# A change to a kernel

A Trainium2 kernel in raw Bass. Each change is traced through the code before it is run; then its result is given, and at the end why.

## The inputs

From the reference program:

~~~python
kernel_name = 'mk_cond_seq_d2_seqx_r8_58cd03'
~~~

The reference program's inputs, by name, type and shape:

~~~text
x: float32 [2, 512, 128]
cond_1024: float32 [2, 128]
L0_cond_ln1_g: float32 [128]
L0_cond_ln1_b: float32 [128]
L0_cond_ln2_g: float32 [128]
L0_cond_ln2_b: float32 [128]
L0_cond_ada_w: float32 [128, 768]
L0_cond_ada_b: float32 [768]
L0_cond_grid_wq: float32 [128, 128]
L0_cond_grid_wk: float32 [128, 128]
L0_cond_grid_wv: float32 [128, 128]
L0_cond_grid_wo: float32 [128, 128]
L0_cond_reg_wq: float32 [128, 128]
L0_cond_reg_wk: float32 [128, 128]
L0_cond_reg_wv: float32 [128, 128]
L0_cond_reg_wo: float32 [128, 128]
L0_cond_ent_wq: float32 [128, 128]
L0_cond_ent_wk: float32 [128, 128]
L0_cond_ent_wv: float32 [128, 128]
L0_cond_ent_wo: float32 [128, 128]
L0_cond_sem_wq: float32 [128, 128]
L0_cond_sem_wk: float32 [128, 128]
L0_cond_sem_wv: float32 [128, 128]
L0_cond_sem_wo: float32 [128, 128]
L0_cond_fus_wg: float32 [512, 4]
L0_cond_fus_bg: float32 [4]
L0_cond_fus_wo: float32 [128, 128]
L0_cond_ffn_w1: float32 [128, 512]
L0_cond_ffn_w2: float32 [512, 128]
L0_cond_ffn_w3: float32 [128, 512]
L1_cond_norm_g: float32 [128]
L1_cond_norm_b: float32 [128]
L1_cond_Wq: float32 [128, 128]
L1_cond_bq: float32 [128]
L1_cond_Wk: float32 [128, 128]
L1_cond_bk: float32 [128]
L1_cond_Wv: float32 [128, 128]
L1_cond_bv: float32 [128]
L1_cond_emb_W: float32 [128, 256]
L1_cond_emb_b: float32 [256]
L1_cond_sn_g: float32 [128]
L1_cond_sn_b: float32 [128]
L1_cond_out_W: float32 [128, 128]
L1_cond_out_b: float32 [128]
~~~

## The kernel

This version passes the check below. Parts that the changes do not touch are left out, as marked.

~~~python
from contextlib import ExitStack
import concourse.bass as bass
from concourse import mybir
F32 = mybir.dt.float32
BF16 = mybir.dt.bfloat16
ALU = mybir.AluOpType
ACT = mybir.ActivationFunctionType
AX = mybir.AxisListType
P = 128
B, S, D = 2, 512, 128
T = B * S
NT = T // P
QT = S // P
H, DH = 16, 8
G = 4
NG = H // G
F = 512
FT = F // P
SCALE = 1.0 / DH ** 0.5
TERMS = 6
DATA = TERMS * DH
MROW = 64
OUTS = 16 * 2 * 3
ROWS = MROW + 3 * G
STEPS = 2 * B * NG
VW = 32
LOOPED = STEPS // 4 - 1
C_GAIN, C_BIAS, C_NG, C_NB, C_BK, C_COND, C_ADA, C_END = 0, 3, 6, 7, 8, 9, 11, 17
A_W, A_GW, A_ID, A_HM, A_LM, A_END = 17, 17 + 768, 17 + 1024, 17 + 1152, 17 + 1280, 17 + 1304
R_G, R_BQ, R_BV, R_OB, R_COND, R_FB, R_END = 0, 256, 384, 512, 640, 896, 900
W_WO, W_FWO, W_FWG, W_W1, W_W3, W_W2, W_QV, W_K, W_OUT, W_END = (
    0, 512, 640, 656, 1168, 1680, 2192, 2448, 2576, 2704)
def program(nc, x, pk_a, pk_b, pk_c, rows, cst_bf, stk_c, stk_o, out):
    ctx = ExitStack()
    with ctx:
        def sb(name, shape, dt=F32):
            return ctx.enter_context(nc.sbuf_tensor(name, shape, dt))
        def sem(name):
            return ctx.enter_context(nc.semaphore(name))
        qk_dram = [[nc.dram_tensor(f"qk_{t}{s}", [B * NG, G, DH, TERMS, S], BF16).ap() for s in "kq"] for t in "gs"]
        v_dram = [nc.dram_tensor(f"v_{t}", [B * NG, P, QT * G * VW], F32).ap() for t in "gs"]
        x_sb = sb("x_sb", [P, NT, D])
        pa = sb("pa", [P, A_END])
        wb = sb("wb", [P, 1536])
        wc = sb("wc", [P, W_END])
# ... lines 46 to 49 left out
        nxs = sb("nxs", [P, B, S])
        v32 = sb("v32", [P, 2, B, NG, QT, G * VW])
        vb = sb("vb", [P, 4, QT, G * VW])
# ... lines 53 to 59 left out
        mprt = sb("mprt", [P, 2, QT, 3, G], BF16)
# ... lines 61 to 71 left out
        gr = sb("gr", [P, B, 2 * D])
        ls = sb("ls", [P, 5 * NT * H])
        lsm = sb("lsm", [P, 2, NT * H])
        wop = sb("wop", [P, B, 4, D + 4])
        a_buf = parts_mem[:, :, :, :, :].rearrange("p a b c d -> p (a b c d)")[:, 0:8192].bitcast(F32) \
            .rearrange("p (n g s) -> p n g s", n=2, g=G)
        kvf = kv[:, :, :, :, :].rearrange("p a b c d -> p (a b c d)")
        resid = [kvf[:, 0:1024], kvf[:, 1024:2048]]
        xh1 = kvf[:, 2048:3072].rearrange("p (t d) -> p t d", t=NT)
        v32f = v32[:, :, :, :, :, :].rearrange("p a b c d e -> p (a b c d e)")
        prod = v32f[:, 0:5120]
        o_loc = v32f[:, 5120:7168].rearrange("p (a t d) -> p a t d", a=2, t=NT)
        woT_sb = oev[:, :].rearrange("p (i c) -> p i c", i=4)
        ident = pa[:, A_ID:A_ID + P]
        hmask = pa[:, A_HM:A_HM + P]
        lmask = pa[:, A_LM:A_LM + 3 * NT]
        ident_b, diag_b = cb[:, 0:P], cb[:, P:2 * P]
        ps = ctx.enter_context(nc.psum_tensor("ps", [P, 8, 512], F32))
        LOCAL_BANKS = (2, 4, 5, 6)
        def bank(i):
            return ps[:, i, :]
        names = """x_in pa_in wb_in wo_in wc_in rw_in cst_in grid0_out sem0_out grid1_out sem1_out v_out out_done
          dve_chain act_chain gp_chain tanh_c siluT silb_ready ada_mm gr_mm ga_ready gr_ready var1 rstd1 xh1_ready xT1
          nx_ready nxs_ready pads qk_mm part1 resid1 part2 part3 tok_mm tok_act ones_set
          primed s_ready s_max split_step m_split mt_ready mt_evac st_ready st_free a_free o_evac ot_ready o_norm o_rec
          loc_scores loc_soft loc_exp loc_sum loc_norm loc_out
          woT woT_sb fold_mm fold_sb oT oT_sb p_mm logits gate_exp x1_done
          var2 rstd2 xh2_ready xT2 nx2 h_mm h_tanh h_v u_ready y_mm x2_done
          var3 rstd3 xh3_ready xT3 nx3 qv_mm k_mm q_max qv_ready q_exp q_ready k_max k_exp kt_mm kt_sb ctx_mm ctx_sb qT qT_sb
          yl_mm var4 rstd4 xh4_ready xT4 h4 h4_tanh u4 z_mm o_ready gb_ready""".split()
        sm = {n: sem(n) for n in names}
        load_done = [sem(f"load_done{u}") for u in range(4)]
        v_done = [sem(f"v_done{u}") for u in range(4)]
        m_done = [sem(f"m_done{u}") for u in range(4)]
        def chainer(eng, s):
            count = [0]
            def link(ins):
                count[0] += 1
                ins.then_inc(s, 1)
                eng.wait_ge(s, count[0])
            return link
# ... lines 113 to 116 left out
        def _(sp):
            sp.dma_start(x_sb[:, :, :], x.rearrange("b (t p) d -> p (b t) d", p=P)).then_inc(sm["x_in"], 16)
            sp.dma_start(pa[:, :], pk_a).then_inc(sm["pa_in"], 16)
            sp.dma_start(wb[:, :], pk_b).then_inc(sm["wb_in"], 16)
            stk_r = stk[:, :, :, :, :].rearrange("r a b c d -> r (a b c d)")
            sp.dma_start(stk_r[DATA:MROW, :], stk_c).then_inc(sm["cst_in"], 16)
            sp.dma_start(stk_r[MROW:ROWS, :], stk_o).then_inc(sm["cst_in"], 16)
            sp.dma_start(cb[:, :], cst_bf).then_inc(sm["cst_in"], 16)
            sp.dma_start(rw[:, :], rows).then_inc(sm["rw_in"], 16)
            def parts_out(ty, b):
                for side in range(2):
                    sp.wait_ge(sm["part3"], 2 * ty + side + 1)
                    dst = qk_dram[ty][side].rearrange("(b g) h d j q -> b (g h d) j q", b=B)[b]
                    for j0, n, first in ((0, 3, 0), (3, 2, 1 - side), (5, 1, 2 - 2 * side)):
                        own = n if side else 1
                        src = parts_mem[:, 2 * ty + side, first:first + own, b, :]
                        sp.dma_start(dst[:, j0:j0 + n, :], src if side else src.broadcast_to([P, n, S])) \
                            .then_inc(qk_out[ty][b], 16)
            def v_to_dram():
                sp.wait_ge(sm["tok_act"], 3 * NT)
                sp.wait_ge(sm["ones_set"], 1)
                for ty in range(2):
                    for bb in range(B):
                        dst = v_dram[ty].rearrange("(b g) p c -> b p g c", b=B)[bb]
                        src = v32[:, ty, bb].rearrange("p g k c -> p g (k c)")
                        sp.dma_start(dst, src).then_inc(sm["v_out"], 16)
            def load_v(u, bg):
                sp.dma_start(vb[:, u, :, :].rearrange("p k c -> p (k c)"),
                             v_dram[u % 2][bass.ds(bg, 1)].rearrange("o p c -> (o p) c")).then_inc(v_done[u], 16)
            def load(u, bg):
                for side in range(2):
                    src = qk_dram[u % 2][side].rearrange("n h d j q -> n (d j) h q")
                    sp.dma_start(stk[0:DATA, u, side, :, :], src[bass.ds(bg, 1)].rearrange("o r h q -> (o r) h q")) \
                        .then_inc(load_done[u], 16)
                sp.dma_start(stk[MROW:ROWS, u, 1, :, :].rearrange("r h q -> r (h q)"), stk_o[:, G * S:2 * G * S]) \
                    .then_inc(load_done[u], 16)
            def max_rows(step, u):
                sp.wait_ge(sm["mt_evac"], step + 1)
                sp.dma_start(stk[MROW:ROWS, u, 1, :, :],
                             mrow[:, u % 2, :].unsqueeze(1).broadcast_to([3 * G, G, S])).then_inc(m_done[u], 16)
            for ty in range(2):
                parts_out(ty, 0)
# ... lines 159 to 161 left out
            v_to_dram()
            sp.dma_start(wc[:, 0:W_W1], pk_c[:, 0:W_W1]).then_inc(sm["wo_in"], 16)
            for u in range(2, 4):
                load(u, 1)
# ... lines 166 to 171 left out
            for b in range(2):
                sp.wait_ge(qk_out[b][1], OUTS)
            sp.dma_start(wc[:, W_W1:W_END], pk_c[:, W_W1:W_END]).then_inc(sm["wc_in"], 16)
            def steps(it, last):
                for u in range(4):
                    n = 4 * it + u
                    if not (last and u == 3):
                        max_rows(n + 1, (u + 1) % 4)
                    if not last:
                        sp.wait_ge(sm["a_free"], 2 + 4 * (n + 1))
                        load(u, 2 * (it + 1) + u // 2)
                        load_v(u, 2 * (it + 1) + u // 2)
# ... lines 184 to 192 left out
        def _(gp):
# ... lines 194 to 198 left out
            def inv_std(k, eps, t0, t1, var, ready):
                gp.wait_ge(*var)
                link(gp.tensor_scalar(rstd[:, k, t0:t1], mv[:, k, t0:t1, 1], eps, None, ALU.add))
                gp.tensor_tensor(rstd[:, k, t0:t1], rstd[:, k, t0:t1], mhalf[:, t0:t1], ALU.pow).then_inc(ready, 1)
            inv_std(0, 1e-6, 0, NT, (sm["var1"], 1), sm["rstd1"])
            gp.wait_ge(sm["nx_ready"], 2)
            for par in range(2):
                gp.tensor_copy(nxs[:, :, par::2], nxb[:, :, 1 - par::2]).then_inc(sm["nxs_ready"], 1)
            gp.wait_ge(sm["tok_act"], 6 * NT)
            gp.wait_ge(sm["v_out"], 16 * 2 * B)
            pv = prod.rearrange("p (n t d) -> p n t d", n=5, t=NT)
# ... lines 210 to 214 left out
            link(gp.tensor_tensor(pg[:, :, 0:2], pg[:, :, 0:2], pg[:, :, 2:4], ALU.add))
            gp.tensor_tensor(ls[:, :].unsqueeze(2), pg[:, :, 0:1], pg[:, :, 1:2], ALU.add).then_inc(sm["loc_scores"], 1)
            gp.wait_ge(sm["loc_norm"], 1)
            for n in range(5):
# ... lines 219 to 252 left out
        gbs = ql[:, 1].rearrange("p t d -> p (t d)")
        def max_evac(act, step, par):
            act.wait_ge(sm["mt_ready"], step + 1)
            act.activation(mrow[:, par, :], bank(7)[0:3 * G, 0:S // 2].bitcast(BF16), ACT.Copy).then_inc(sm["mt_evac"], 1)
        def gate_exp(act, t):
            act.wait_ge(sm["logits"], t + 1)
            act.activation(gate[:, t, 4:8], gate[:, t, 0:4], ACT.Exp, bias=gate[:, t, 8:9],
                           accum_out=gate[:, t, 9:10]).then_inc(sm["gate_exp"], 1)
        @block.scalar
        def _(act):
            link = chainer(act, sm["act_chain"])
            act.sem_inc(sm["st_free"], 2)
# ... lines 265 to 272 left out
            for n in range(4):
                act.wait_ge(sm["qk_mm"], n + 1)
                src = ps[:, 4 + 2 * (n % 2):6 + 2 * (n % 2), :]
                act.activation(parts_mem[:, n, 0], src, ACT.Copy, scale=SCALE if n % 2 else 1.0).then_inc(sm["part1"], 1)
                act.wait_ge(sm["resid1"], n + 1)
                act.activation(parts_mem[:, n, 1], resid[n % 2].rearrange("p (b s) -> p b s", b=B), ACT.Copy) \
                    .then_inc(sm["part2"], 1)
            act.wait_ge(sm["ones_set"], 1)
            for t in range(NT):
                act.wait_ge(sm["tok_mm"], t + 1)
                bk = bank(4 + t % 4)
                act.activation(ql[:, :, t, :], bk[:, 0:256].rearrange("p (a d) -> p a d", a=2), ACT.Copy, scale=SCALE) \
                    .then_inc(sm["tok_act"], 1)
                for ty in range(2):
                    dst = v32[:, ty, t // QT, :, t % QT, :].rearrange("p g (h c) -> p g h c", h=G)[:, :, :, 0:DH]
                    src = bk[:, 256 + P * ty:384 + P * ty].rearrange("p (g h c) -> p g h c", g=NG, h=G)
                    act.activation(dst, src, ACT.Copy).then_inc(sm["tok_act"], 1)
            act.wait_ge(sm["part3"], 4)
            for j in range(3 * NT):
                act.wait_ge(sm["tok_mm"], NT + j + 1)
                src = bank(LOCAL_BANKS[j % 4])
                if j % 3 < 2:
                    dst = kv[:, 1 - j % 3:4 - j % 3:2, :, j // 3, :]
                    act.activation(dst, src.rearrange("p (n a d) -> p n a d", n=2, a=2), ACT.Copy).then_inc(sm["tok_act"], 1)
                else:
                    act.activation(kv[:, 4, :, j // 3, :], src[:, 0:256].rearrange("p (a d) -> p a d", a=2), ACT.Copy) \
                        .then_inc(sm["tok_act"], 1)
                if j == 3 * NT // 2 - 1:
                    max_evac(act, 0, 0)
            act.wait_ge(sm["woT"], 1)
            act.activation(woT_sb, bank(7).rearrange("p (i c) -> p i c", i=4), ACT.Copy).then_inc(sm["woT_sb"], 1)
            def o_evac(n):
                act.wait_ge(sm["a_free"], 4 * n + 2)
                act.wait_ge(sm["ot_ready"], n + 1)
                act.activation(oev[:, :], bank(6), ACT.Copy).then_inc(sm["o_evac"], 1)
            def steps(it, last):
                for u in range(4):
                    n = 4 * it + u
                    for kt in range(QT):
                        act.wait_ge(sm["a_free"], 4 * n + kt + 1)
                        for p in range(2):
                            act.wait_ge(sm["st_ready"], 8 * n + 2 * kt + p + 1)
                            act.activation(a_buf[:, kt % 2, 2 * p:2 * p + 2, :], ps[:, 2 + 2 * p:4 + 2 * p, :], ACT.Exp) \
                                .then_inc(sm["st_free"], 1)
                            if kt == 0 and p == 0:
                                o_evac(n)
                            if kt == 2 and p == 0 and not (last and u == 3):
                                max_evac(act, n + 1, (u + 1) % 2)
                        if last and u == 0 and kt == 0:
                            act.wait_ge(sm["loc_soft"], 1)
                            act.activation(ls[:, :], ls[:, :], ACT.Exp).then_inc(sm["loc_exp"], 1)
            act.wait_ge(sm["grid1_out"], OUTS)
            act.wait_ge(sm["sem1_out"], OUTS)
            act.wait_ge(sm["primed"], 1)
            with act.Fori(0, LOOPED) as it:
                steps(it, False)
            steps(LOOPED, True)
            o_evac(STEPS)
            act.wait_ge(sm["loc_out"], 1)
            for t in range(NT):
# ... lines 333 to 362 left out
            for b in range(B):
                act.wait_ge(sm["qT"], b + 1)
                act.activation(qT_sb[:, b, :], bank(2 + b), ACT.Copy).then_inc(sm["qT_sb"], 1)
            for b in range(B):
                act.wait_ge(sm["xT4"], b + 1)
# ... lines 368 to 372 left out
        def _(dve):
            link = chainer(dve, sm["dve_chain"])
            def stats(k, t, src):
                link(dve.bn_stats(bst[:, t, :], src))
                return dve.bn_aggr(mv[:, k, t, :], bst[:, t, :])
            def normalise(k, t, dst, src):
                return dve.tensor_scalar(dst, src, mv[:, k, t, 0:1], rstd[:, k, t:t + 1], ALU.subtract, ALU.mult)
            dve.wait_ge(sm["x_in"], 16)
# ... lines 381 to 387 left out
            link(dve.scalar_tensor_tensor(sil[:, 1, :], sil[:, 0, :], 1.0, pa[:, C_COND:C_COND + B], ALU.add, ALU.mult))
            dve.tensor_scalar(sil[:, 2, :], sil[:, 1, :], 0.5, None, ALU.mult).then_inc(sm["siluT"], 1)
            dve.wait_ge(sm["siluT"], 1)
            dve.tensor_copy(silb[:, :, :], sil[:, 2, :].unsqueeze(2).broadcast_to([P, B, P])).then_inc(sm["silb_ready"], 1)
            dve.wait_ge(sm["var1"], 1)
            dve.wait_ge(sm["rstd1"], 1)
# ... lines 394 to 404 left out
            for n in range(4):
                src = ps[:, 4 + 2 * (n % 2):6 + 2 * (n % 2), :]
                r = resid[n % 2].rearrange("p (b s) -> p b s", b=B)
                dve.wait_ge(sm["part1"], n + 1)
                dve.scalar_tensor_tensor(r, src, SCALE if n % 2 else 1.0, parts_mem[:, n, 0], ALU.mult, ALU.subtract) \
                    .then_inc(sm["resid1"], 1)
                dve.wait_ge(sm["resid1"], n + 1)
                dve.wait_ge(sm["part2"], n + 1)
                dve.tensor_tensor(parts_mem[:, n, 2], r, parts_mem[:, n, 1], ALU.subtract).then_inc(sm["part3"], 1)
            dve.wait_ge(sm["gr_mm"], 1)
            dve.wait_ge(sm["rw_in"], 16)
            link(dve.tensor_tensor(gr[:, :, :], bank(3).rearrange("p (b c) -> p b c", b=B),
                                   rw[:, R_G:R_G + 256].unsqueeze(1).broadcast_to([P, B, 256]), ALU.add))
            dve.tensor_scalar(gr[:, :, D:2 * D], gr[:, :, D:2 * D], 0.5, None, ALU.mult).then_inc(sm["gr_ready"], 1)
            def row_max(step, r, par):
                dve.wait_ge(sm["s_ready"], 16 * step + r + 1)
                dve.tensor_reduce(mneg[:, par, r:r + 1], bank(r % 2), AX.X, ALU.max, negate=True) \
                    .then_inc(sm["s_max"], 1)
            def split(step, par, again):
                m = mneg[:, par, :].rearrange("p (h q) -> p q h", h=G)
                r = mres[:, par, :].rearrange("p (h q) -> p q h", h=G)
                dve.wait_ge(sm["s_max"], 16 * (step + 1))
                if again:
                    dve.wait_ge(sm["mt_ready"], step - 1)
                dve.tensor_copy(mprt[:, par, :, 0, :], m).then_inc(sm["split_step"], 1)
                dve.wait_ge(sm["split_step"], 4 * step + 1)
                dve.tensor_tensor(r, m, mprt[:, par, :, 0, :], ALU.subtract).then_inc(sm["split_step"], 1)
                dve.wait_ge(sm["split_step"], 4 * step + 2)
                dve.tensor_copy(mprt[:, par, :, 1, :], r).then_inc(sm["split_step"], 1)
                dve.wait_ge(sm["split_step"], 4 * step + 3)
                dve.tensor_tensor(r, r, mprt[:, par, :, 1, :], ALU.subtract).then_inc(sm["split_step"], 1)
                dve.wait_ge(sm["split_step"], 4 * step + 4)
                dve.tensor_copy(mprt[:, par, :, 2, :], r).then_inc(sm["m_split"], 1)
            def o_norm(n, ty, slot):
                t7 = bank(7).rearrange("p (n c) -> p n c", c=VW)
                t4d = bank(7).rearrange("p (q h c) -> p q h c", q=QT, c=VW)
                dve.wait_ge(sm["ot_ready"], n + 2)
                dve.reciprocal(orec[:, :].unsqueeze(2), t7[:, :, DH:DH + 1]).then_inc(sm["o_rec"], 1)
                dve.wait_ge(sm["o_rec"], n + 1)
                dst = o_sb[:, ty, :, bass.ds(slot, 1), :].rearrange("p q o (h d) -> p q (o h) d", d=DH)
                inv = orec[:, :].rearrange("p (q h) -> p q h", q=QT).unsqueeze(3).broadcast_to([P, QT, G, DH])
                dve.tensor_tensor(dst, t4d[:, :, :, 0:DH], inv, ALU.mult).then_inc(sm["o_norm"], 1)
            for step in range(2):
                for r in range(4 * G):
                    row_max(step, r, step)
                split(step, step, False)
            dve.wait_ge(sm["tok_act"], 6 * NT)
            dve.memset(bank(6), 1.0).then_inc(sm["primed"], 1)
            dve.wait_ge(sm["fold_mm"], 1)
            for i in range(4):
                src = ps[:, 2 + i // 2, 256 * (i % 2):256 * (i % 2) + D + 4]
                for b in range(B):
                    dve.tensor_tensor(wop[:, b, i, 0:D], src[:, 0:D], gr[:, b, 0:D], ALU.mult)
                    ins = dve.tensor_copy(wop[:, b, i, D:D + 4], src[:, D:D + 4])
            ins.then_inc(sm["fold_sb"], 1)
            def steps(it, last):
                for u in range(4):
                    n = 4 * it + u
                    ahead = not (last and u >= 2)
                    for kt in range(QT):
                        for r in range(4 * kt, 4 * kt + 4):
                            if ahead:
                                row_max(n + 2, r, u % 2)
                            if r == 2:
                                o_norm(n, (u + 1) % 2, 2 * it + (u + 1) // 2)
                    if ahead:
                        split(n + 2, u % 2, True)
            with dve.Fori(0, LOOPED) as it:
                steps(it, False)
            dve.wait_ge(sm["loc_scores"], 1)
            lr = ls[:, 0:3 * NT * H].rearrange("p (n h) -> p n h", h=H)
            link(dve.tensor_tensor(lr, lr, lmask.unsqueeze(2).broadcast_to([P, 3 * NT, H]), ALU.add))
            l5 = ls[:, :].rearrange("p (n c) -> p n c", n=5)
            link(dve.tensor_tensor(lsm[:, :, :], l5[:, 0:4:3, :], l5[:, 1:5:3, :], ALU.max))
            link(dve.tensor_tensor(lsm[:, 0, :], lsm[:, 0, :], l5[:, 2, :], ALU.max))
            dve.tensor_tensor(l5[:, 0:3, :], l5[:, 0:3, :], lsm[:, 0:1, :].broadcast_to([P, 3, NT * H]), ALU.subtract)
            dve.tensor_tensor(l5[:, 3:5, :], l5[:, 3:5, :], lsm[:, 1:2, :].broadcast_to([P, 2, NT * H]), ALU.subtract) \
                .then_inc(sm["loc_soft"], 1)
            dve.wait_ge(sm["loc_exp"], 1)
            link(dve.tensor_tensor(lsm[:, :, :], l5[:, 0:4:3, :], l5[:, 1:5:3, :], ALU.add))
            link(dve.tensor_tensor(lsm[:, 0, :], lsm[:, 0, :], l5[:, 2, :], ALU.add))
            link(dve.reciprocal(lsm[:, :, :], lsm[:, :, :]))
            dve.tensor_tensor(l5[:, 0:3, :], l5[:, 0:3, :], lsm[:, 0:1, :].broadcast_to([P, 3, NT * H]), ALU.mult)
            dve.tensor_tensor(l5[:, 3:5, :], l5[:, 3:5, :], lsm[:, 1:2, :].broadcast_to([P, 2, NT * H]), ALU.mult) \
                .then_inc(sm["loc_norm"], 1)
            steps(LOOPED, True)
            o_norm(STEPS, 1, B * NG)
            def p_out(t):
                a = 2 * (t % 3)
                return ps[:, a:a + 2, :].rearrange("p n (i c) -> p (n i) c", i=2)
            for t in range(NT + 1):
                if t < NT:
                    g = gate[:, t, :]
                    dve.wait_ge(sm["p_mm"], t + 1)
                    link(dve.tensor_reduce(g[:, 0:4], p_out(t)[:, :, D:132].rearrange("p i c -> p c i"), AX.X, ALU.add))
                    link(dve.tensor_tensor(g[:, 0:4], g[:, 0:4], rw[:, R_FB:R_FB + 4], ALU.add))
                    dve.tensor_reduce(g[:, 8:9], g[:, 0:4], AX.X, ALU.max, negate=True).then_inc(sm["logits"], 1)
                if t >= 1:
                    k = t - 1
# ... lines 504 to 555 left out
            for b in range(B):
# ... lines 557 to 559 left out
                link(dve.tensor_tensor(k[:, 1:2], k[:, 0:1], pa[:, C_BK:C_BK + 1], ALU.add))
                dve.tensor_tensor(k[:, 2:3], pa[:, C_BK:C_BK + 1], k[:, 1:2], ALU.subtract).then_inc(sm["k_max"], 1)
                dve.wait_ge(sm["qv_mm"], b + 1)
                qv = ps[:, 2 + 2 * b:4 + 2 * b, :].rearrange("p n (t c) -> p (n t) c", t=2)
# ... lines 564 to 612 left out
        def ffn_out(pe, b):
            pe.wait_ge(sm["u_ready"], FT * (b + 1))
            for t in range(QT):
                for f in range(FT):
                    ins = pe.matmul(bank(6 + b)[:, P * t:P * (t + 1)], u_sb[:, f, b, P * t:P * (t + 1)],
                                    wc[:, W_W2 + P * f:W_W2 + P * (f + 1)], start=f == 0, stop=f == FT - 1)
            ins.then_inc(sm["y_mm"], 1)
        @block.tensor
        def _(pe):
            pe.sem_inc(sm["ot_ready"], 1)
            pe.sem_inc(sm["a_free"], 2)
# ... lines 624 to 632 left out
            ins.then_inc(sm["gr_mm"], 1)
            def transposes(bk, src, dst, ready, base):
                for t in range(QT):
                    pe.wait_ge(ready, base + t + 1)
                    ins = pe.transpose(bank(bk)[:, P * t:P * (t + 1)], src[:, base + t, :], ident)
                ins.then_inc(dst, 1)
            for b in range(B):
                transposes(b, xh1, sm["xT1"], sm["xh1_ready"], QT * b)
            pe.wait_ge(sm["wb_in"], 16)
            pe.wait_ge(sm["nx_ready"], 2)
            for n in range(4):
                if n >= 2:
                    pe.wait_ge(sm["resid1"], n - 1)
                for b in range(B):
                    ins = pe.matmul(bank(4 + 2 * (n % 2) + b), wb[:, P * n:P * (n + 1)], nxb[:, b, :],
                                    start=True, stop=True)
                ins.then_inc(sm["qk_mm"], 1)
            def tokens(t, shift):
                b, q = t // QT, t % QT
                return nxp[:, b, 1 + shift + P * q:1 + shift + P * (q + 1)]
            for t in range(NT):
                if t < 4:
                    pe.wait_ge(sm["resid1"], 3 + t // 2)
                else:
                    pe.wait_ge(sm["tok_act"], 3 * (t - 3))
                pe.matmul(bank(4 + t % 4), tokens(t, 0), wb[:, 512:1024], start=True, stop=True).then_inc(sm["tok_mm"], 1)
            def local_products(t):
                b, q = t // QT, t % QT
                for k in range(3):
                    j = 3 * t + k
                    pe.wait_ge(sm["tok_act"], 3 * NT + max(j - 3, 0))
                    dst = bank(LOCAL_BANKS[j % 4])
                    if k == 0:
                        ins = pe.matmul(dst, tokens(t, 0), wb[:, 1024:1536], start=True, stop=True)
                    elif k == 1:
                        pe.matmul(dst[:, 0:256], tokens(t, -1), wb[:, 1024:1280], start=True, stop=True)
                        ins = pe.matmul(dst[:, 256:512], tokens(t, 1), wb[:, 1024:1280], start=True, stop=True)
                    else:
                        ins = pe.matmul(dst[:, 0:256], nxs[:, b, P * q:P * (q + 1)], wb[:, 1280:1536], start=True, stop=True)
                    ins.then_inc(sm["tok_mm"], 1)
            def score(u, r, step):
                h, q = r // QT, r % QT
                dst = bank(r % 2)
                if step is not None:
                    pe.wait_ge(sm["s_max"], 16 * step + r - 1)
                ins = pe.matmul(dst, stk[:, u, 1, h, P * q:P * (q + 1)], stk[:, u, 0, h, :], start=True, stop=u % 2 == 1)
                if u % 2 == 0:
                    ins = pe.matmul(dst[:, P * q:P * (q + 1)], ident_b, diag_b, start=False, stop=True)
                ins.then_inc(sm["s_ready"], 1)
            def score_t(u, kt, h, step):
                if h % 2 == 0:
                    pe.wait_ge(sm["st_free"], 8 * step + 2 * kt + h // 2 + 1)
                dst = bank(2 + h)
                ins = pe.matmul(dst, stk[:, u, 0, h, P * kt:P * (kt + 1)], stk[:, u, 1, h, :], start=True, stop=u % 2 == 1)
                if u % 2 == 0:
                    ins = pe.matmul(dst[:, P * kt:P * (kt + 1)], ident_b, diag_b, start=False, stop=True)
                if h % 2 == 1:
                    ins.then_inc(sm["st_ready"], 1)
            def weighted(u, kt, step):
                pe.wait_ge(sm["st_free"], 2 + 8 * step + 2 * kt + 2)
                if kt == 0:
                    pe.wait_ge(sm["o_evac"], step + 1)
                for h in range(G):
                    ins = pe.matmul(bank(6)[VW * h:VW * (h + 1), :], vb[:, u, kt, VW * h:VW * (h + 1)],
                                    a_buf[:, kt % 2, h, :], start=kt == 0, stop=kt == QT - 1)
                ins.then_inc(sm["a_free"], 1)
            def o_back(n):
                pe.wait_ge(sm["mt_evac"], n + 1)
                pe.wait_ge(sm["o_evac"], n + 1)
                for q in range(QT):
                    ins = pe.transpose(bank(7)[:, P * q:P * (q + 1)], oev[:, P * q:P * (q + 1)], ident)
                ins.then_inc(sm["ot_ready"], 1)
            def max_t(step, par, normed):
                pe.wait_ge(sm["m_split"], step + 1)
                if normed is not None:
                    pe.wait_ge(sm["o_norm"], normed)
                for q in range(QT):
                    ins = pe.transpose(bank(7)[0:3 * G, P // 2 * q:P // 2 * (q + 1)].bitcast(BF16),
                                       mprt[:, par, q].rearrange("p c h -> p (c h)"), ident_b)
                ins.then_inc(sm["mt_ready"], 1)
            pe.wait_ge(sm["cst_in"], 48)
            pe.wait_ge(sm["nxs_ready"], 2)
            pe.wait_ge(sm["gr_ready"], 1)
            for step in range(2):
                pe.wait_ge(load_done[step], 48)
                for r in range(4 * G):
                    score(step, r, step if 16 * step + r >= 2 else None)
                    if r % QT == QT - 1:
                        local_products(G * step + r // QT)
                if step == 0:
                    max_t(0, 0, None)
            pe.wait_ge(sm["wo_in"], 16)
            pe.wait_ge(sm["mt_evac"], 1)
            for i in range(4):
                ins = pe.transpose(bank(7)[:, P * i:P * (i + 1)], wc[:, W_WO + P * i:W_WO + P * (i + 1)], ident)
            ins.then_inc(sm["woT"], 1)
            pe.wait_ge(sm["woT_sb"], 1)
            for i in range(4):
                dst = ps[:, 2 + i // 2, 256 * (i % 2):256 * (i % 2) + D + 4]
                pe.matmul(dst[:, 0:D], woT_sb[:, i, :], wc[:, W_FWO:W_FWO + D], start=True, stop=True)
                ins = pe.matmul(dst[:, D:D + 4], woT_sb[:, i, :], wc[:, W_FWG + 4 * i:W_FWG + 4 * (i + 1)],
                                start=True, stop=True)
            ins.then_inc(sm["fold_mm"], 1)
            pe.wait_ge(m_done[0], 16)
            pe.wait_ge(sm["fold_sb"], 1)
            for h in range(G):
                score_t(0, 0, h, 0)
            def steps(it, last):
                for u in range(4):
                    n = 4 * it + u
                    ahead = not (last and u >= 2)
                    w = (u + 2) % 4
                    for kt in range(QT):
                        if kt == 0 and ahead:
                            pe.wait_ge(load_done[w], 48 * (it + 1 + (u >= 2)))
                        more = not (last and u == 3 and kt == 3)
                        if kt == 3 and more:
                            pe.wait_ge(m_done[(u + 1) % 4], 16 * (it + 1 + (u == 3)))
                        def st(h):
                            if more and kt < 3:
                                score_t(u, kt + 1, h, n)
                            elif more:
                                score_t((u + 1) % 4, 0, h, n + 1)
                        def s(i):
                            if ahead:
                                score(w, 4 * kt + i, n + 2)
                        s(0)
                        st(0)
                        s(1)
                        st(1)
                        if kt == 0:
                            pe.wait_ge(v_done[u], 16 * (it + 1))
                        weighted(u, kt, n)
                        if kt == 0:
                            o_back(n)
                        if kt == 1 and not (last and u == 3):
                            max_t(n + 1, (u + 1) % 2, n + 1)
                        s(2)
                        st(2)
                        st(3)
                        s(3)
            with pe.Fori(0, LOOPED) as it:
                steps(it, False)
            steps(LOOPED, True)
            pe.wait_ge(sm["o_norm"], STEPS)
            pe.wait_ge(sm["o_evac"], STEPS + 1)
            for q in range(QT):
                ins = pe.transpose(bank(7)[:, P * q:P * (q + 1)], oev[:, P * q:P * (q + 1)], ident)
            ins.then_inc(sm["ot_ready"], 1)
            def out_t(t):
                b, q = t // QT, t % QT
                if t == 1:
                    pe.wait_ge(sm["o_norm"], STEPS + 1)
                if t >= 2:
                    pe.wait_ge(sm["oT_sb"], t - 1)
                def tile(ty):
                    first = b * NG + 1
                    return o_sb[:, ty, q, first:first + NG, :].rearrange("p g c -> p (g c)")
# ... lines 791 to 793 left out
                ins.then_inc(sm["oT"], 1)
            pe.wait_ge(sm["o_norm"], STEPS + 1)
            pe.wait_ge(sm["loc_out"], 1)
            out_t(0)
            pe.wait_ge(sm["fold_sb"], 1)
            for t in range(NT):
                if t + 1 < NT:
# ... lines 801 to 812 left out
            for b in range(B):
                pe.wait_ge(sm["nx2"], B)
                for f in range(FT):
# ... lines 816 to 819 left out
                    pe.matmul(bank(2 * (n % 3) + 1), wc[:, W_W3 + P * f:W_W3 + P * (f + 1)], nT[:, b, :],
                              start=True, stop=True).then_inc(sm["h_mm"], 1)
                    if b == 1 and f == 2:
                        ffn_out(pe, 0)
# ... lines 824 to 827 left out
            for b in range(B):
                pe.wait_ge(sm["nx3"], b + 1)
                pe.matmul(bank(6 + b), wc[:, W_K:W_K + D], nT[:, b, :], start=True, stop=True).then_inc(sm["k_mm"], 1)
                for t in range(QT):
                    ins = pe.matmul(ps[:, 2 + 2 * b + t // 2, 256 * (t % 2):256 * (t % 2 + 1)], nT[:, b, P * t:P * (t + 1)],
# ... lines 833 to 899 left out
    return (np.eye(P, dtype=np.float32), hmask, lmask.reshape(P, 3 * NT), cst_bf.astype(bf),
            stk_c.reshape(MROW - DATA, -1).astype(bf), stk_o.reshape(3 * G, -1).astype(bf))
def kernel(**inputs):
# ... lines 903 to 909 left out
    def block(w, j):
        return w[..., P * j:P * (j + 1)]
# ... lines 912 to 930 left out
    args = [nc.dram_tensor(k, v.shape, mybir.dt.from_np(v.dtype), kind="ExternalInput").ap() for k, v in arrays.items()]
    args.append(nc.dram_tensor("out", (B, S, D), F32, kind="ExternalOutput").ap())
# ... lines 933 to 936 left out
~~~

## The check

Each version is built for the chip and then run in the instruction-level simulator with its race detector on. The run must end, and the outputs must be finite and agree with the reference within bounds. A version can fail by a data race, a semaphore race, a deadlock, NaN or inf, wrong values, a read of memory that it has not written, or a refusal by the build. The simulator fills memory that was never written with NaN and refuses most reads of bytes that still belong to an earlier tile. The race detector takes semaphore waits and drains, with what follows from them, as order. Queue order serves between TensorE's matmuls and transposes, except in the row-tile case below; on another engine it does not order a compute instruction's write after an earlier compute instruction's read, whatever the distance. It also counts as data races, when nothing orders them, two engines on one PSUM bank and 32-partition quadrant, reads included; two matmuls from different row tiles of one tiling mode into one bank and quadrant; and two Pool instructions in which different Q7 cores both read or both write the same 16 partitions, the cores being counted from each operand's start partition. A wait on an engine's compute instruction covers its earlier compute instructions. Most reads of SBUF or PSUM bytes last written under another tensor's name are refused, padding included.

## Change 1, to the kernel above

~~~diff
--- before.py
+++ after.py
@@ -314,7 +314,7 @@
                             act.wait_ge(sm["st_ready"], 8 * n + 2 * kt + p + 1)
                             act.activation(a_buf[:, kt % 2, 2 * p:2 * p + 2, :], ps[:, 2 + 2 * p:4 + 2 * p, :], ACT.Exp) \
                                 .then_inc(sm["st_free"], 1)
-                            if kt == 0 and p == 0:
+                            if kt == 0 and p == 1:
                                 o_evac(n)
                             if kt == 2 and p == 0 and not (last and u == 3):
                                 max_evac(act, n + 1, (u + 1) % 2)
@@ -420,26 +420,29 @@
                 dve.wait_ge(sm["s_ready"], 16 * step + r + 1)
                 dve.tensor_reduce(mneg[:, par, r:r + 1], bank(r % 2), AX.X, ALU.max, negate=True) \
                     .then_inc(sm["s_max"], 1)
-            def split(step, par, again):
+            def split(step, par, k):
                 m = mneg[:, par, :].rearrange("p (h q) -> p q h", h=G)
                 r = mres[:, par, :].rearrange("p (h q) -> p q h", h=G)
-                dve.wait_ge(sm["s_max"], 16 * (step + 1))
-                if again:
-                    dve.wait_ge(sm["mt_ready"], step - 1)
-                dve.tensor_copy(mprt[:, par, :, 0, :], m).then_inc(sm["split_step"], 1)
-                dve.wait_ge(sm["split_step"], 4 * step + 1)
-                dve.tensor_tensor(r, m, mprt[:, par, :, 0, :], ALU.subtract).then_inc(sm["split_step"], 1)
-                dve.wait_ge(sm["split_step"], 4 * step + 2)
-                dve.tensor_copy(mprt[:, par, :, 1, :], r).then_inc(sm["split_step"], 1)
-                dve.wait_ge(sm["split_step"], 4 * step + 3)
-                dve.tensor_tensor(r, r, mprt[:, par, :, 1, :], ALU.subtract).then_inc(sm["split_step"], 1)
-                dve.wait_ge(sm["split_step"], 4 * step + 4)
-                dve.tensor_copy(mprt[:, par, :, 2, :], r).then_inc(sm["m_split"], 1)
-            def o_norm(n, ty, slot):
+                if k == 0:
+                    dve.wait_ge(sm["s_max"], 16 * (step + 1))
+                else:
+                    dve.wait_ge(sm["split_step"], 4 * step + k)
+                if k == 0:
+                    dve.tensor_copy(mprt[:, par, :, 0, :], m).then_inc(sm["split_step"], 1)
+                elif k == 1:
+                    dve.tensor_tensor(r, m, mprt[:, par, :, 0, :], ALU.subtract).then_inc(sm["split_step"], 1)
+                elif k == 2:
+                    dve.tensor_copy(mprt[:, par, :, 1, :], r).then_inc(sm["split_step"], 1)
+                elif k == 3:
+                    dve.tensor_tensor(r, r, mprt[:, par, :, 1, :], ALU.subtract).then_inc(sm["split_step"], 1)
+                else:
+                    dve.tensor_copy(mprt[:, par, :, 2, :], r).then_inc(sm["m_split"], 1)
+            def o_inv(n):
                 t7 = bank(7).rearrange("p (n c) -> p n c", c=VW)
-                t4d = bank(7).rearrange("p (q h c) -> p q h c", q=QT, c=VW)
                 dve.wait_ge(sm["ot_ready"], n + 2)
                 dve.reciprocal(orec[:, :].unsqueeze(2), t7[:, :, DH:DH + 1]).then_inc(sm["o_rec"], 1)
+            def o_norm(n, ty, slot):
+                t4d = bank(7).rearrange("p (q h c) -> p q h c", q=QT, c=VW)
                 dve.wait_ge(sm["o_rec"], n + 1)
                 dst = o_sb[:, ty, :, bass.ds(slot, 1), :].rearrange("p q o (h d) -> p q (o h) d", d=DH)
                 inv = orec[:, :].rearrange("p (q h) -> p q h", q=QT).unsqueeze(3).broadcast_to([P, QT, G, DH])
@@ -447,7 +450,8 @@
             for step in range(2):
                 for r in range(4 * G):
                     row_max(step, r, step)
-                split(step, step, False)
+                    if step == 1 and r < 5:
+                        split(0, 0, r)
             dve.wait_ge(sm["tok_act"], 6 * NT)
             dve.memset(bank(6), 1.0).then_inc(sm["primed"], 1)
             dve.wait_ge(sm["fold_mm"], 1)
@@ -465,10 +469,12 @@
                         for r in range(4 * kt, 4 * kt + 4):
                             if ahead:
                                 row_max(n + 2, r, u % 2)
-                            if r == 2:
+                            if r < 5 and not (last and u == 3):
+                                split(n + 1, (u + 1) % 2, r)
+                            if r == 4:
+                                o_inv(n)
+                            if r == 5:
                                 o_norm(n, (u + 1) % 2, 2 * it + (u + 1) // 2)
-                    if ahead:
-                        split(n + 2, u % 2, True)
             with dve.Fori(0, LOOPED) as it:
                 steps(it, False)
             dve.wait_ge(sm["loc_scores"], 1)
@@ -488,6 +494,7 @@
             dve.tensor_tensor(l5[:, 3:5, :], l5[:, 3:5, :], lsm[:, 1:2, :].broadcast_to([P, 2, NT * H]), ALU.mult) \
                 .then_inc(sm["loc_norm"], 1)
             steps(LOOPED, True)
+            o_inv(STEPS)
             o_norm(STEPS, 1, B * NG)
             def p_out(t):
                 a = 2 * (t % 3)
@@ -688,14 +695,17 @@
                     ins = pe.matmul(dst[:, P * kt:P * (kt + 1)], ident_b, diag_b, start=False, stop=True)
                 if h % 2 == 1:
                     ins.then_inc(sm["st_ready"], 1)
-            def weighted(u, kt, step):
-                pe.wait_ge(sm["st_free"], 2 + 8 * step + 2 * kt + 2)
-                if kt == 0:
-                    pe.wait_ge(sm["o_evac"], step + 1)
+            def weighted(u, kt, step, half):
+                if half == 0:
+                    pe.wait_ge(sm["st_free"], 2 + 8 * step + 2 * kt + 2)
+                    if kt == 0:
+                        pe.wait_ge(sm["o_evac"], step + 1)
+                q = slice(S // 2 * half, S // 2 * (half + 1))
                 for h in range(G):
-                    ins = pe.matmul(bank(6)[VW * h:VW * (h + 1), :], vb[:, u, kt, VW * h:VW * (h + 1)],
-                                    a_buf[:, kt % 2, h, :], start=kt == 0, stop=kt == QT - 1)
-                ins.then_inc(sm["a_free"], 1)
+                    ins = pe.matmul(bank(6)[VW * h:VW * (h + 1), q], vb[:, u, kt, VW * h:VW * (h + 1)],
+                                    a_buf[:, kt % 2, h, q], start=kt == 0 and half == 0, stop=kt == QT - 1 and half == 1)
+                if half == 1:
+                    ins.then_inc(sm["a_free"], 1)
             def o_back(n):
                 pe.wait_ge(sm["mt_evac"], n + 1)
                 pe.wait_ge(sm["o_evac"], n + 1)
@@ -758,19 +768,20 @@
                                 score(w, 4 * kt + i, n + 2)
                         s(0)
                         st(0)
+                        st(1)
                         s(1)
-                        st(1)
                         if kt == 0:
                             pe.wait_ge(v_done[u], 16 * (it + 1))
-                        weighted(u, kt, n)
-                        if kt == 0:
-                            o_back(n)
+                        weighted(u, kt, n, 0)
                         if kt == 1 and not (last and u == 3):
                             max_t(n + 1, (u + 1) % 2, n + 1)
                         s(2)
                         st(2)
                         st(3)
                         s(3)
+                        weighted(u, kt, n, 1)
+                        if kt == 0:
+                            o_back(n)
             with pe.Fori(0, LOOPED) as it:
                 steps(it, False)
             steps(LOOPED, True)
~~~

### Trace

1. Hunks in order.
 - ACT `steps`: `o_evac(n)` moves from after the p=0 Exp to after the p=1 Exp of kt=0. Touches bank 6, `oev`, `o_evac`.
 - DVE `split(step, par, k)`: five one-instruction pieces. The `mt_ready` wait goes. Touches `mneg`, `mres`, `mprt`, `split_step`, `m_split`.
 - DVE `o_inv(n)` is cut out of `o_norm`: the `ot_ready` wait and the reciprocal from bank 7 into `orec`.
 - DVE prologue: `split(step, step, False)` after each step becomes `if step == 1 and r < 5: split(0, 0, r)` inside the r loop.
 - DVE `steps`: `split(n + 1, (u + 1) % 2, r)` for r<5, `o_inv(n)` at r=4, `o_norm` at r=5. The trailing `split(n + 2, ...)` goes.
 - DVE tail: `o_inv(STEPS)` before `o_norm(STEPS, ...)`.
 - PE `weighted(..., half)`: two column halves of bank 6, `a_free` after half 1.
 - PE `steps`: `st(1)` before `s(1)`, half 1 and `o_back(n)` at the end of each kt.

2. ACT move. `o_evac(n)` waits `a_free` 4n+2 and `ot_ready` n+1. With the initial 2, `a_free` 4n+2 means that all weighted groups through step n-1 are complete. `ot_ready` starts at 1, so n+1 means that `o_back(n-1)` is done. Both lie in PE's step n-1. The p=1 Exp needs `st_ready` 8n+2, which comes from `score_t` issued in kt=3 of step n-1. No PE instruction that ACT needs here waits on `o_evac(n)`: the next `score_t` for kt=1 waits only for `st_free` 8n+3 and 8n+4, both Exps before the evacuation. This closes.

3. Does dropping `dve.wait_ge(sm["mt_ready"], step - 1)` leave the write of `mprt[par]` unordered after `max_t(step-2)`? In the grid, `split(n+1)` runs at step n and must follow `max_t(n-1)`, issued in PE step n-2 at kt=1. The k=0 piece waits `s_max` 16(n+2). That count includes the row maxima of step n+1, each behind an `s_ready` wait on scores issued in PE step n-1, after `max_t(n-1)`. A wait on a PE instruction covers earlier ones, so the order holds, also for n=STEPS-2 where `ahead` is false. The read of `mres` in piece k=4 of split(n-1) is covered too, because `max_t(n-1)` waited for `m_split`.

4. Is `mneg` overwritten early? At step n, `row_max(n + 2, r, u % 2)` writes half u%2 while `split(n + 1, (u + 1) % 2, ...)` reads the other half. The values of step n in half u%2 were read by pieces 0 and 1 of split(n) in step n-1. Piece 2 waited `split_step` 4n+2, so those reads are finished before step n's writes. `split_step` gets four increments a step from pieces 0 to 3, which matches the wait 4·step+4 in piece 4.

5. DVE prologue, first trips. Old: step 0 ran 16 `row_max`, then the whole of split(0), giving `m_split` 1. New: step 0 runs 16 `row_max` only, `s_max` reaching 16. Step 1, r=0: `row_max(1, 0, 1)` comes first and waits `s_ready` 16·1+0+1 = 17. Only then does `split(0, 0, 0)` follow. The last piece, `split(0, 0, 4)`, which alone increments `m_split`, comes after `row_max(1, 4, 1)`, which waits `s_ready` 21.

6. Who supplies `s_ready` 17? Only `ins.then_inc(sm["s_ready"], 1)` in `score`. The PE prologue is not altered by the diff: for step 0 it issues 16 scores with `local_products`, then `if step == 0: max_t(0, 0, None)`, and only on the next trip the scores of step 1. `max_t(0, 0, None)` begins with `pe.wait_ge(sm["m_split"], step + 1)`, that is `m_split` 1. So PE, after 16 scores (`s_ready` = 16), stops until `m_split` is 1, while DVE stops at `s_ready` 17 before any piece of split(0).

7. Can another increment or another order break this? `m_split` is raised only in the `else` branch of `split`, on DVE, and `s_ready` only in `score`, on PE. A wait stands in its engine's instruction stream, so DVE does not run the split pieces ahead of `row_max(1, 0, 1)`. On PE, the Trainium skill's tensor engine page allows only a pull-ahead of LDWEIGHTS in the queue; matmuls stay in program order, so no score of step 1 can be made before the `m_split` wait is met. ACT cannot help: its local evacuation loop stops at j=11 in `max_evac(act, 0, 0)`, which waits for `mt_ready` 1 from the same blocked `max_t`. The cycle PE → `m_split` → DVE → `s_ready` → PE is closed on every schedule.

8. Are the waits before that point met, so that the cycle is reached? PE's last scores of step 0 wait `s_max` 14 at most (r=15), given by DVE's `row_max` of step 0, which has nothing in between. `local_products` for j up to 11 waits `tok_act` at most 24+8 = 32, and ACT evacuates through j=11 before its `max_evac`. These pass, and the stop lies in the prologue before the grid.

9. Remaining places, briefly. `weighted` half 1 at kt=0 has `start` false: by the Trainium skill's PSUM page a first matmul clears the bits of the whole bank in the quadrants written. Half 0 of the same h sits in its own 32-partition quadrant, so half 1 overwrites and later kt accumulate. K is 128, so only column tiles differ. The slices are 256 columns, legal.

10. `o_back(n)` at the end of kt=0 precedes score r=4, and DVE's `o_inv(n)` at r=4 comes after that row's maximum. `max_t(n+1)` in kt=1 follows score r=5, which `o_norm` at r=5 needs through `row_max`. It waits `m_split` n+2 and `o_norm` n+1, both then obtainable. The tail's `o_inv(STEPS)` waits `ot_ready` STEPS+2, given by the final transposes. The grid itself would proceed.

11. Weighing: the grid reordering closes in each place. The prologue does not: split(0) was pushed into DVE's step-1 loop while PE's `max_t(0, 0, None)` stayed before PE's step-1 scores. This is certain on every schedule and met before the grid, so the forecast is that PE and DVE wait on each other for ever.

Verdict before the run: it deadlocks (chance of passing: 2 in 100).

### Result

The version deadlocked.

~~~text
DeadlockException: Deadlock detected!
simulate(): machine quiescent with 37 timeline(s) still parked — deadlock:
  core 0 I-118: parked on SemWait { wait: SyncWait { sync_type: semaphore, id: 144, ant_name: Some("mt_evac"), wait_mode: sem_ge_imm, wait_value: Some(1), wait_reg: None }, receive_overhead_ns: 0 }
  core 0 I-2011: parked on SemWait { wait: SyncWait { sync_type: semaphore, id: 142, ant_name: Some("m_split"), wait_mode: sem_ge_imm, wait_value: Some(1), wait_reg: None }, receive_overhead_ns: 29 }
  core 0 I-233: parked on SemWait { wait: SyncWait { sync_type: semaphore, id: 136, ant_name: Some("tok_act"), wait_mode: sem_ge_imm, wait_value: Some(48), wait_reg: None }, receive_overhead_ns: 8 }
  core 0 I-362: parked on SemWait { wait: SyncWait { sync_type: semaphore, id: 143, ant_name: Some("mt_ready"), wait_mode: sem_ge_imm, wait_value: Some(1), wait_reg: None }, receive_overhead_ns: 8 }
[cut]
~~~

## Trying a fix

Steps 5 to 7 found this: I-2011 is PE's `max_t(0, 0, None)` parked on `m_split` 1, and I-362 and I-118 wait behind it for `mt_ready` 1 and `mt_evac` 1. All of `split(0)` must precede DVE's first `row_max` of step 1.

~~~diff
--- before.py
+++ after.py
@@ -451,6 +451,7 @@
                 for r in range(4 * G):
                     row_max(step, r, step)
-                    if step == 1 and r < 5:
-                        split(0, 0, r)
+                if step == 0:
+                    for k in range(5):
+                        split(0, 0, k)
             dve.wait_ge(sm["tok_act"], 6 * NT)
             dve.memset(bank(6), 1.0).then_inc(sm["primed"], 1)
~~~

The five pieces need only `s_max` 16 and their own `split_step` counts, so `m_split` reaches 1 before DVE asks for `s_ready` 17. The first grid step still supplies `split(1)` before its `max_t(1)`. The risk is a fault in the grid order that the prologue hid; the counts of `ot_ready`, `o_rec`, `a_free` and `m_split` close when recounted, including the last steps, so a pass is likely. Chance of passing: 93 in 100.

The patched version passed the check.

The pass confirms that finishing `split(0)` before step 1 breaks the cycle, and that the changed grid runs in the simulator; the patched version was not run on a chip. It cures the fault and gives up only the mixing of split(0) with step 1's maxima. "All of `split(0)` must precede" is too strong: by the printed waits, `max_t(0, 0, None)` could instead follow step 1's score r=4, before r=7's local products (untried).

## Why change 1 failed

The rule comes from the code: two engines' in-order streams may not each hold, behind a wait on the other, the increment that the other needs. In the passing kernel the whole of split(0) ran before any step-1 row, so PE's transposes could go on to the next scores. A chip would hang too (not run); the Trainium skill's page on debugging hangs names unsatisfiable semaphore waits as a cause.

The trace in hindsight. The forecast was right. Step 6 decided it, step 7 closed the cycle between PE and DVE and showed that ACT cannot break it, and step 8 rightly showed that it is reached.

Step 1 is loose in one place: `o_back(n)` stands under `if kt == 0`, so it runs at the end of kt=0 only, as step 10 has it. The result prints PE's and ACT's waits as traced; DVE's wait on 17 is not in the printed part. The failing run never reached the grid, so for steps 2 to 4, 9 and 10 the evidence is the patched version, which passes in the simulator with every grid line of the change in place.

To carry over. When one engine's work is delayed into a later loop trip, check whether the consumer's wait on it still stands before the instructions that feed that trip, in the prologue as well as in the steady loop.
